# Output projection and hand-over to the expert phase: later waits for the second half of the head pairs, and store waits moved across the phase boundary

A Trainium2 kernel in raw Bass, reviewed for correctness before it was run.

## The reference

~~~python
import numpy as np
import jax
import jax.numpy as jnp
def _softmax(x, axis=-1):
    return jax.nn.softmax(x, axis=axis)
def _gelu(x):
    return jax.nn.gelu(x, approximate=True)
def _silu(x):
    return jax.nn.silu(x)
def _sigmoid(x):
    return jax.nn.sigmoid(x)
def _layernorm(x, axis=-1, eps=1e-05):
    m = jnp.mean(x, axis=axis, keepdims=True)
    v = jnp.var(x, axis=axis, keepdims=True)
    return (x - m) / jnp.sqrt(v + eps)
def _scatter_add(tgt, idx, src, axis=0):
    return tgt.at[idx].add(src)
def _segment_sum(src, seg, n):
    return jax.ops.segment_sum(src, seg, n)
kernel_name = 'mk_xattn_ffn_d1_seqx_r4_f2c84f'
def setup_inputs(seed: int=0):
    np.random.seed(seed)
    _w = jnp.asarray
    def _rec_inputs():
        import jax
        import jax.numpy as jnp
        _rk = jax.random.key(seed)
        x = 7.22e-05 + 1 * jax.random.normal(jax.random.fold_in(_rk, 1), (1, 2048, 256), jnp.float32)
        _lenS = 2048 - jax.random.randint(jax.random.fold_in(_rk, 7), (1,), 0, max(1, 2048 // 4) + 1, jnp.int32)
        _lenS2 = 1601 - jax.random.randint(jax.random.fold_in(_rk, 8), (1,), 0, max(1, 1601 // 4) + 1, jnp.int32)
        _ctx_768P = jax.random.normal(jax.random.fold_in(_rk, 11), (1, 16, 192), jnp.float32)
        _ctx_768c = jax.random.dirichlet(jax.random.fold_in(_rk, 511), 0.3 * jnp.ones((16,), jnp.float32), (1, 1601))
        _ctx_768t = jnp.einsum('bsk,bkd->bsd', _ctx_768c, _ctx_768P)
        _ctx_768t = _ctx_768t * jax.lax.rsqrt(jnp.mean(jnp.square(_ctx_768t)) + 1e-12) * 0.953939
        ctx_768 = 2.09791e-05 + 1.00001 * (_ctx_768t + 0.3 * jax.random.normal(jax.random.fold_in(_rk, 611), (1, 1601, 192), jnp.float32))
        return (x, ctx_768)
    x, ctx_768 = _rec_inputs()
    def _L0_xattn_setup():
        import jax, jax.numpy as jnp
        import numpy as np
        HEADS = 16
        DIM_HEAD = 64
        key = jax.random.key(seed)
        ks = jax.random.split(key, 7)
        B, Nq, Dq = (4, 512, 256)
        Nk, Dc = (256, 192)
        inner = HEADS * DIM_HEAD
        sq = 1.0 / np.sqrt(Dq)
        sc = 1.0 / np.sqrt(Dc)
        si = 1.0 / np.sqrt(inner)
        return {'x': jax.random.normal(ks[0], (B, Nq, Dq), dtype=jnp.float32), 'context': jax.random.normal(ks[1], (B, Nk, Dc), dtype=jnp.float32), 'Wq': jax.random.normal(ks[2], (Dq, inner), dtype=jnp.float32) * sq, 'Wk': jax.random.normal(ks[3], (Dc, inner), dtype=jnp.float32) * sc, 'Wv': jax.random.normal(ks[4], (Dc, inner), dtype=jnp.float32) * sc, 'Wo': jax.random.normal(ks[5], (inner, Dq), dtype=jnp.float32) * si, 'bo': jax.random.normal(ks[6], (Dq,), dtype=jnp.float32) * 0.01}
    _L0_xattn_all = _L0_xattn_setup()
    _L0_xattn_in = {k: v for k, v in _L0_xattn_all.items() if k in ('Wq', 'Wk', 'Wv', 'Wo', 'bo')}
    del _L0_xattn_all
    def _L0_ffn_setup():
        import jax, jax.numpy as jnp
        import numpy as np
        DIM = 256
        NUM_EXPERTS = 8
        HIDDEN = 1024
        CAP_FACTOR = 2.0
        B, S = (4, 512)
        key = jax.random.key(seed)
        ks = jax.random.split(key, 6)
        scale_r = 1.0 / np.sqrt(DIM)
        scale_1 = 1.0 / np.sqrt(DIM)
        scale_2 = 1.0 / np.sqrt(HIDDEN)
        return {'x': jax.random.normal(ks[0], (B, S, DIM), dtype=jnp.float32), 'router_w': jax.random.uniform(ks[1], (NUM_EXPERTS, DIM), jnp.float32, -scale_r, scale_r), 'w1': jax.random.uniform(ks[2], (NUM_EXPERTS, DIM, HIDDEN), jnp.float32, -scale_1, scale_1), 'b1': jax.random.uniform(ks[3], (NUM_EXPERTS, HIDDEN), jnp.float32, -scale_1, scale_1), 'w2': jax.random.uniform(ks[4], (NUM_EXPERTS, HIDDEN, DIM), jnp.float32, -scale_2, scale_2), 'b2': jax.random.uniform(ks[5], (NUM_EXPERTS, DIM), jnp.float32, -scale_2, scale_2)}
    _L0_ffn_all = _L0_ffn_setup()
    _L0_ffn_in = {k: v for k, v in _L0_ffn_all.items() if k in ('router_w', 'w1', 'b1', 'w2', 'b2')}
    del _L0_ffn_all
    return {'x': x, 'ctx_768': ctx_768, 'L0_xattn_Wq': _L0_xattn_in['Wq'], 'L0_xattn_Wk': _L0_xattn_in['Wk'], 'L0_xattn_Wv': _L0_xattn_in['Wv'], 'L0_xattn_Wo': _L0_xattn_in['Wo'], 'L0_xattn_bo': _L0_xattn_in['bo'], 'L0_ffn_router_w': _L0_ffn_in['router_w'], 'L0_ffn_w1': _L0_ffn_in['w1'], 'L0_ffn_b1': _L0_ffn_in['b1'], 'L0_ffn_w2': _L0_ffn_in['w2'], 'L0_ffn_b2': _L0_ffn_in['b2']}
def reference(x, ctx_768, L0_xattn_Wq, L0_xattn_Wk, L0_xattn_Wv, L0_xattn_Wo, L0_xattn_bo, L0_ffn_router_w, L0_ffn_w1, L0_ffn_b1, L0_ffn_w2, L0_ffn_b2):
    import jax
    import jax.numpy as jnp
    def _L0_xattn_ref(x, context, Wq, Wk, Wv, Wo, bo):
        import jax, jax.numpy as jnp
        import numpy as np
        HEADS = 16
        DIM_HEAD = 64
        B, Nq, _ = x.shape
        Nk = context.shape[1]
        h, dh = (HEADS, DIM_HEAD)
        q = (x @ Wq).reshape(B, Nq, h, dh)
        k = (context @ Wk).reshape(B, Nk, h, dh)
        v = (context @ Wv).reshape(B, Nk, h, dh)
        scale = 1.0 / jnp.sqrt(jnp.asarray(dh, dtype=x.dtype))
        scores = jnp.einsum('bqhd,bkhd->bhqk', q, k) * scale
        attn = jax.nn.softmax(scores, axis=-1)
        out = jnp.einsum('bhqk,bkhd->bqhd', attn, v).reshape(B, Nq, h * dh)
        return out @ Wo + bo
    def _L0_ffn_ref(x, router_w, w1, b1, w2, b2):
        import jax, jax.numpy as jnp
        import numpy as np
        DIM = 256
        NUM_EXPERTS = 8
        HIDDEN = 1024
        CAP_FACTOR = 2.0
        B, S = (4, 512)
        Bz, Sz, Dz = x.shape
        E = router_w.shape[0]
        capacity = max(1, int(Sz * CAP_FACTOR / E) + 1)
        scores = jax.nn.softmax(jnp.einsum('bsd,ed->bse', x, router_w), axis=-1)
        scores_t = jnp.swapaxes(scores, 1, 2)
        gate_vals, sel_idx = jax.lax.top_k(scores_t, capacity)
        b_idx = jnp.arange(Bz)[:, None, None]
        tokens = x[b_idx, sel_idx]
        h = jnp.einsum('becd,edh->bech', tokens, w1) + b1[None, :, None, :]
        h = jax.nn.gelu(h, approximate=False)
        y = jnp.einsum('bech,ehd->becd', h, w2) + b2[None, :, None, :]
        gated = y * gate_vals[..., None]
        out = jnp.zeros_like(x).at[b_idx, sel_idx].add(gated)
        return out
    x = x + _L0_xattn_ref(_layernorm(x, axis=-1), ctx_768, L0_xattn_Wq, L0_xattn_Wk, L0_xattn_Wv, L0_xattn_Wo, L0_xattn_bo)
    x = x + _L0_ffn_ref(_layernorm(x, axis=-1), L0_ffn_router_w, L0_ffn_w1, L0_ffn_b1, L0_ffn_w2, L0_ffn_b2)
    return x
_drawn_inputs = setup_inputs
def setup_inputs(seed=0):
    import zlib
    import numpy as np
    out = dict(_drawn_inputs(seed))
    spreads = {}
    factors = {'L0_xattn_bo': 6.099, 'L0_ffn_b1': 8.0, 'L0_ffn_b2': 8.0}
    for name, (base, spread) in spreads.items():
        noise = np.random.default_rng([zlib.crc32(name.encode()), seed]).standard_normal(out[name].shape)
        drawn = base * np.exp(spread * noise) if base else spread * noise
        out[name] = jnp.asarray(drawn.astype(out[name].dtype))
    for name, factor in factors.items():
        out[name] = (out[name] * factor).astype(out[name].dtype)
    return out
~~~

## The kernel before

This version passed the check below.

Parts that the change does not touch are left out, as marked.

~~~python
from contextlib import ExitStack
import concourse.bass as bass
from concourse import mybir
ALU = mybir.AluOpType
ACT = mybir.ActivationFunctionType
AX = mybir.AxisListType
F32 = mybir.dt.float32
F32R = mybir.dt.float32r
BF16 = mybir.dt.bfloat16
I32 = mybir.dt.int32
U32 = mybir.dt.uint32
P = 128
EPS = 1e-5
def raw(ap):
    return ap.bitcast(F32)
class Shapes:
    def __init__(self, x, ctx, wq, router_w, w1):
        self.NT, self.D = x.shape[1], x.shape[2]
        self.NK, self.DC = ctx.shape[1], ctx.shape[2]
        self.DI = wq.shape[1]
        self.DH = 64
        self.H = self.DI // self.DH
# ... lines 23 to 47 left out
def head_parts(S, G, hd):
    HP = P // 2
# ... lines 50 to 52 left out
MJOBS = 32
ROUGH_LEAD = 2
# ... lines 55 to 59 left out
def phase_prologue(nc, S, A, G, sem):
    with ExitStack() as ctx:
        def sb(name, shape, dt=F32):
            return ctx.enter_context(nc.sbuf_tensor(name, shape, dt))
        TT, KT, KD, LAST = S.TT, S.KT, S.KD, S.LAST
        HP = P // 2
# ... lines 66 to 78 left out
        ps = [ctx.enter_context(nc.psum_tensor(f"pro_ps{i}", [P, 512], F32)) for i in range(8)]
        VS = KT * 2 * P // S.DI
# ... lines 81 to 98 left out
        NTJ = len(tjobs)
# ... lines 100 to 108 left out
        LOADS = (48, 16, 48)
        NPJ = 4
# ... lines 111 to 333 left out
UNITS = 4
LAG = 2
RING = 4
DVE_TILES = (2, 5, 9, 12)
POOL_TILES = (0, 1, 3, 4, 6, 7, 8, 10, 11)
PROJ_SLOTS = (4, 6, 8, 10)
DEN_SLOT, MROW_SLOT = 3, 11
REC_SLOT, NORM_SLOT = 7, 12
MAHEAD = 3
PLACES = 3
PROJ_JOBS = 2 * len(PROJ_SLOTS)
# ... lines 345 to 350 left out
def phase_attention(nc, S, A, G, sem):
    KT, DH, NP, UQ, QC, KC, MC = S.KT, S.DH, S.NP, S.UQ, S.QC, S.KC, S.MC
    HP = P // 2
    SLOTS = UNITS * KT
    SCALE = float(DH) ** -0.5
    NMU = UQ // P
    ND, NPL = len(DVE_TILES) - 1, len(POOL_TILES) - 1
    assert SLOTS % RING == 0
    with ExitStack() as ctx:
        def sb(name, shape, dt=F32):
            return ctx.enter_context(nc.sbuf_tensor(name, shape, dt))
# ... lines 362 to 379 left out
        ps_s = ctx.enter_context(nc.psum_tensor("ps_s", [P, 2, 2 * QC], F32))
        ps_m = ctx.enter_context(nc.psum_tensor("ps_m", [P, 2, QC], F32))
        ps_o = ctx.enter_context(nc.psum_tensor("ps_o", [P, QC], F32))
        ps_x = ctx.enter_context(nc.psum_tensor("ps_x", [P, QC], F32))
# ... lines 384 to 705 left out
            def _(pe):
                pe_maxt(pe, 0)
                for j, ahead in [(j, 1) for j, at in rough_places() if at // PLACES < MAHEAD]:
                    pe_rough(pe, 0, 1, j, MJOBS + j)
                pe_pair(pe, 0, first=True)
                with pe.Fori(1, NP - 1) as p:
                    pe_pair(pe, p)
                pe_pair(pe, NP - 1, last=True)
                for g in range(SLOTS - LAG, SLOTS):
                    pe_pv(pe, g, (NP - 1) * SLOTS + g, NP * UNITS - 1, NP - 1)
                pe.wait_ge(den_copied, NP * UNITS - 1)
                pe_den(pe, UNITS - 1, NP * UNITS - 1)
            @block.scalar
            def _(act):
                act_mrow(act, 0)
                act_pair(act, 0, first=True)
                with act.Fori(1, NP - 1) as p:
                    act_pair(act, p)
                act_pair(act, NP - 1, last=True)
                act_o(act, NP * UNITS - 1)
                act_den(act, NP * UNITS - 1)
            @block.vector
            def _(dve):
                dve_max(dve, 0)
                for j, ahead in [(j, 1) for j, at in rough_places() if at // PLACES < MAHEAD]:
                    dve_rough(dve, j, 1, MJOBS + j)
                dve_pair(dve, 0, first=True)
                with dve.Fori(1, NP - 1) as p:
                    dve_pair(dve, p)
                dve_pair(dve, NP - 1, last=True)
                add_tile(dve, ND - 1, UNITS - 1, NP * UNITS - 1, NP * SLOTS - KT, dve=True)
            @block.gpsimd
            def _(pool):
                pool_pair(pool, 0, first=True)
                with pool.Fori(1, NP) as p:
                    pool_pair(pool, p)
                pool_join(pool, UNITS - 1, NP * UNITS - 1)
def phase_output(nc, S, A, G, sem, out):
    TT, D, E, NP, QC = S.TT, S.D, S.E, S.NP, S.QC
    BT = QC // P
    NB = TT // BT
    HN = 5 * NP // 8
    with ExitStack() as ctx:
        def sb(name, shape, dt=F32):
            return ctx.enter_context(nc.sbuf_tensor(name, shape, dt))
        wo_hi, wo_lo = G.wo_hi, G.wo_lo
        ot = [G.ot0, sb("ot1", [P, NP, QC])[:]]
        bo_sb = sb("bo_sb", [P, D])
        ot_hi = [sb(f"ot_hi{b}", [P, NP, QC], F32R) for b in range(2)]
        ot_lo = [sb(f"ot_lo{b}", [P, NP, QC], F32R) for b in range(2)]
        x1 = sb("x1", [P, TT, D])
        xn = sb("xn2", [P, TT, D + E])
        xn_t = sb("xn_t", [P, S.KD, QC])
        rw_in = sb("rw_in", [E, D])
        rw_t = sb("rw_t", [P, S.KD, E])
        b1_in = sb("b1_in", [E * S.HT, P])
        stats, mv = sb("ln2_stats", [P, TT, 6]), sb("ln2_mv", [P, TT, 2])
        std, rstd, nt, eps = sb("ln2_std", [P, TT]), sb("ln2_rstd", [P, TT]), sb("ln2_nt", [P, TT]), sb("ln2_eps", [P, 1])
        lg = sb("lg", [P, TT, E])
        lmax, lsum, lrec = sb("lmax", [P, TT]), sb("lsum", [P, TT]), sb("lrec", [P, TT])
        ps_y = ctx.enter_context(nc.psum_tensor("ps_out", [P, 2, QC], F32))
        ps_t = ctx.enter_context(nc.psum_tensor("ps_out_t", [P, 2, QC], F32))
        ps_l = ctx.enter_context(nc.psum_tensor("ps_logits", [P, TT, E], F32))
        ps_r = ctx.enter_context(nc.psum_tensor("ps_small", [P, QC], F32))
        bo_loaded, small_loaded = sem("bo_loaded"), sem("small_loaded")
        x_loaded = [sem(f"x_loaded{b}") for b in range(NB)]
        ot_loaded = [sem(f"ot_loaded{b}") for b in range(2)]
        ot_hi_done, ot_lo_dve, ot_lo_pool = sem("ot_hi_done"), sem("ot_lo_dve"), sem("ot_lo_pool")
        biased, eps_set = sem("biased"), sem("eps_set")
        y_ready, x1_done = sem("y_ready"), sem("x1_done")
        stats_done, mv_done, std_done, rstd_done, xn_done = (sem(f"ln2_{n}_done") for n in ("stats", "mv", "std", "rstd", "xn"))
        small_t, small_copied = sem("small_t"), sem("small_copied")
        t_ready, t_copied, logits_ready = sem("xn_t_ready"), sem("xn_t_copied"), sem("logits_ready")
        softmax, exp_l = sem("softmax_steps"), sem("logits_exp")
        x1_stored, table_stored = sem("x1_stored"), sem("table_stored")
        xv = A["x"][0].rearrange("(t p) d -> p t d", p=P)
        ov = out[0].rearrange("(t p) d -> p t d", p=P)
        tv = G.table.rearrange("(t p) d -> p t d", p=P)
        with nc.Block() as block:
            @block.sync
            def _(sp):
                def load_ot(b, pairs):
                    sp.dma_start(ot[b % 2][:, pairs, :], G.o_scr[pairs, :, b * QC:(b + 1) * QC].rearrange("h p q -> p h q")).then_inc(ot_loaded[b % 2], 16)
                G.last_den(sp)
                load_ot(0, slice(NP - 1, NP))
                load_ot(1, slice(0, NP))
                sp.dma_start(bo_sb[:], A["bo"].rearrange("(o n) -> o n", o=1).to_broadcast([P, D])).then_inc(bo_loaded, 16)
                for b in range(NB):
                    sp.dma_start(x1[:, b * BT:(b + 1) * BT, :], xv[:, b * BT:(b + 1) * BT, :]).then_inc(x_loaded[b], 16)
                    if b == 0:
                        sp.dma_start(rw_in[:], A["router_w"]).then_inc(small_loaded, 16)
                        sp.dma_start(b1_in[:], A["b1"].rearrange("e (h p) -> (e h) p", p=P)).then_inc(small_loaded, 16)
                G.last_sp_rec(sp)
                G.last_store(sp)
                for b in range(2, NB):
                    sp.wait_ge(ot_hi_done, 2 * (b - 1))
                    sp.wait_ge(ot_lo_dve, b - 1)
                    sp.wait_ge(ot_lo_pool, b - 1)
                    load_ot(b, slice(0, NP))
                for b in range(NB):
                    sp.wait_ge(x1_done, (b + 1) * BT)
                    sp.dma_start(ov[:, b * BT:(b + 1) * BT, :], x1[:, b * BT:(b + 1) * BT, :]).then_inc(x1_stored, 16)
                    sp.wait_ge(xn_done, (b + 1) * BT)
                    sp.dma_start(tv[:, b * BT:(b + 1) * BT, 0:D], xn[:, b * BT:(b + 1) * BT, 0:D]).then_inc(table_stored, 16)
                sp.wait_ge(softmax, 5)
                sp.dma_start(tv[:, :, D:D + E], xn[:, :, D:D + E]).then_inc(table_stored, 16)
                sp.wait_ge(x1_stored, 16 * NB)
                sp.wait_ge(table_stored, 16 * NB + 16)
            @block.gpsimd
            def _(pool):
                def bias(b):
                    pool.wait_ge(x_loaded[b], 16)
                    pool.tensor_tensor(x1[:, b * BT:(b + 1) * BT, :], x1[:, b * BT:(b + 1) * BT, :],
                                       bo_sb[:, None, :].to_broadcast([P, BT, D]), ALU.add).then_inc(biased, 1)
                def lo(b):
                    pool.wait_ge(ot_hi_done, 2 * b + 2)
                    if b >= 2:
                        pool.wait_ge(y_ready, (b - 1) * BT)
                    pool.tensor_tensor(ot_lo[b % 2][:, HN:NP, :], ot[b % 2][:, HN:NP, :], raw(ot_hi[b % 2][:, HN:NP, :]),
                                       ALU.subtract).then_inc(ot_lo_pool, 1)
                lo(0)
                pool.wait_ge(bo_loaded, 16)
                bias(0)
                for b in range(1, NB):
                    lo(b)
                    bias(b)
            @block.scalar
            def _(act):
                def hi(b):
                    if b >= 2:
                        act.wait_ge(y_ready, (b - 1) * BT)
                    if b >= 1:
                        act.wait_ge(ot_loaded[b % 2], 16 * (b // 2 + 1))
                    act.activation(ot_hi[b % 2][:, 0:HN, :], ot[b % 2][:, 0:HN, :], ACT.Copy).then_inc(ot_hi_done, 1)
                    if b == 0:
                        act.wait_ge(ot_loaded[b], 16)
                    act.activation(ot_hi[b % 2][:, HN:NP, :], ot[b % 2][:, HN:NP, :], ACT.Copy).then_inc(ot_hi_done, 1)
                hi(0)
                hi(1)
                act.wait_ge(small_t, 1)
                act.activation(rw_t[:].rearrange("p k e -> p (k e)"), ps_r[:, 0:S.KD * E], ACT.Copy).then_inc(small_copied, 1)
                act.activation(G.b1_t[:], ps_r[:, S.KD * E:S.KD * E + E * S.HT], ACT.Copy).then_inc(small_copied, 1)
                act.wait_ge(eps_set, 1)
                for b in range(NB):
                    act.wait_ge(mv_done, (b + 1) * BT)
                    act.activation(std[:, b * BT:(b + 1) * BT], mv[:, b * BT:(b + 1) * BT, 1], ACT.Sqrt,
                                   bias=eps[:, 0:1]).then_inc(std_done, 1)
                    if b + 2 < NB:
                        hi(b + 2)
                    act.wait_ge(t_ready, b + 1)
                    if b >= 1:
                        act.wait_ge(logits_ready, b)
                    act.activation(xn_t[:], ps_t[:], ACT.Copy).then_inc(t_copied, 1)
                act.wait_ge(softmax, 2)
                act.activation(lg[:], lg[:], ACT.Exp).then_inc(exp_l, 1)
            @block.vector
            def _(dve):
                def lo(b):
                    dve.wait_ge(ot_hi_done, 2 * b + 1)
                    if b >= 2:
                        dve.wait_ge(y_ready, (b - 1) * BT)
                    dve.tensor_tensor(ot_lo[b % 2][:, 0:HN, :], ot[b % 2][:, 0:HN, :], raw(ot_hi[b % 2][:, 0:HN, :]),
                                      ALU.subtract).then_inc(ot_lo_dve, 1)
                dve.memset(eps[:], EPS).then_inc(eps_set, 1)
                lo(0)
                G.last_dve_rec(dve)
                lo(1)
                for b in range(NB):
                    dve.wait_ge(biased, b + 1)
                    for t in range(b * BT, (b + 1) * BT):
                        dve.wait_ge(y_ready, t + 1)
                        dve.tensor_tensor(x1[:, t, :], ps_y[:, t % 2, 0:D], x1[:, t, :], ALU.add).then_inc(x1_done, 1)
                        if t == 1:
                            G.last_norm(dve)
                        if t % BT == 1 and 2 <= b + 1 < NB:
                            lo(b + 1)
                        dve.wait_ge(x1_done, t + 1)
                        dve.bn_stats(stats[:, t, :], x1[:, t, :]).then_inc(stats_done, 1)
                        dve.wait_ge(stats_done, t + 1)
                        dve.bn_aggr(mv[:, t, :], stats[:, t, :]).then_inc(mv_done, 1)
                    g = slice(b * BT, (b + 1) * BT)
                    dve.wait_ge(std_done, b + 1)
                    dve.reciprocal(rstd[:, g], std[:, g]).then_inc(rstd_done, 1)
                    dve.wait_ge(rstd_done, 5 * b + 1)
                    refine_rstd(dve, mv[:, g, 1], rstd[:, g], nt[:, g], rstd_done, 5 * b + 1)
                    for t in range(b * BT, (b + 1) * BT):
                        dve.tensor_scalar(xn[:, t, 0:D], x1[:, t, :], mv[:, t, 0:1], rstd[:, t:t + 1],
                                          ALU.subtract, ALU.mult).then_inc(xn_done, 1)
                dve.wait_ge(logits_ready, NB)
                dve.tensor_reduce(lmax[:], ps_l[:], AX.X, ALU.max).then_inc(softmax, 1)
                dve.wait_ge(softmax, 1)
                dve.tensor_tensor(lg[:], ps_l[:], lmax[:, :, None].to_broadcast([P, TT, E]), ALU.subtract).then_inc(softmax, 1)
                dve.wait_ge(exp_l, 1)
                dve.tensor_reduce(lsum[:], lg[:], AX.X, ALU.add).then_inc(softmax, 1)
                dve.wait_ge(softmax, 3)
                dve.reciprocal(lrec[:], lsum[:]).then_inc(softmax, 1)
                dve.wait_ge(softmax, 4)
                dve.tensor_tensor(xn[:, :, D:D + E], lg[:], lrec[:, :, None].to_broadcast([P, TT, E]), ALU.mult).then_inc(softmax, 1)
                dve.tensor_tensor(G.scores[:], lg[:].rearrange("p t e -> p e t"), lrec[:, None, :].to_broadcast([P, E, TT]),
                                  ALU.mult).then_inc(softmax, 1)
            @block.tensor
            def _(pe):
                def transposes(b):
                    pe.wait_ge(xn_done, (b + 1) * BT)
                    if b >= 1:
                        pe.wait_ge(t_copied, b)
                    for k in range(S.KD):
                        for i in range(BT):
                            last = pe.transpose(ps_t[:, k, i * P:(i + 1) * P], xn[:, b * BT + i, k * P:(k + 1) * P], G.ident[:])
                    last.then_inc(t_ready, 1)
                def logits(b):
                    pe.wait_ge(t_copied, b + 1)
                    for i in range(BT):
                        for k in range(S.KD):
                            last = pe.matmul(ps_l[:, b * BT + i, :], xn_t[:, k, i * P:(i + 1) * P], rw_t[:, k, :],
                                             start=(k == 0), stop=(k == S.KD - 1))
                    last.then_inc(logits_ready, 1)
                def small():
                    pe.wait_ge(small_loaded, 32)
                    for k in range(S.KD):
                        pe.transpose(ps_r[:, k * E:(k + 1) * E], rw_in[:, k * P:(k + 1) * P], G.ident[0:E, 0:E])
                    pe.transpose(ps_r[:, S.KD * E:S.KD * E + E * S.HT], b1_in[:], G.ident[0:E * S.HT, 0:E * S.HT]).then_inc(small_t, 1)
                for b in range(NB):
                    pe.wait_ge(ot_hi_done, 2 * b + 2)
                    pe.wait_ge(ot_lo_dve, b + 1)
                    pe.wait_ge(ot_lo_pool, b + 1)
                    for i in range(BT):
                        t = b * BT + i
                        if t >= 2:
                            pe.wait_ge(x1_done, t - 1)
                        cols = slice(i * P, (i + 1) * P)
                        n = 0
                        for h in range(NP):
                            for o, w in ((ot_hi[b % 2], wo_hi), (ot_hi[b % 2], wo_lo), (ot_lo[b % 2], wo_hi)):
                                last = pe.matmul(ps_y[:, t % 2, 0:D], o[:, h, cols], w[:, h, :], start=(n == 0), stop=(n == 3 * NP - 1))
                                n += 1
                        last.then_inc(y_ready, 1)
                        if i == 1 and b == 0:
                            small()
                        if i == 2 and b >= 1:
                            transposes(b - 1)
                        if i == 3 and b >= 1:
                            if b == 1:
                                pe.wait_ge(small_copied, 2)
                            logits(b - 1)
                transposes(NB - 1)
                logits(NB - 1)
RT = 104
SEARCH_BITS = 30
def phase_experts(nc, S, A, G, sem, out):
    TT, D, E, HT, KD, CAP = S.TT, S.D, S.E, S.HT, S.KD, S.CAP
    ST = -(-CAP // RT)
    TAIL = CAP - (ST - 1) * RT
    NS = CAP + 3 - (CAP + 3) % 4
    HS = NS // 2
    ROUNDS = SEARCH_BITS // 2
    TJ = 3
    assert E * TT == P and TAIL % 2 == 1 and NS <= ST * RT and HS % 2 == 0
    rows = [RT] * (ST - 1) + [TAIL]
    with ExitStack() as ctx:
        def sb(name, shape, dt=F32):
            return ctx.enter_context(nc.sbuf_tensor(name, shape, dt))
        def ps(name, shape):
            return ctx.enter_context(nc.psum_tensor(name, shape, F32))
        scores_t = sb("scores_t", [P, P])
        cand = sb("cand", [P, 4], I32)
        step = sb("step", [P, 3], I32)
        reached = sb("reached", [P, 3, P], BF16)
        part = sb("part", [P, 3], BF16)
        thr_all = sb("thr_all", [P, P])
        ones_b = sb("ones_b", [P, P], BF16)
        same = sb("same", [P, E, TT], BF16)
        before = sb("before", [P, P], BF16)
        mask = sb("mask", [P, 2, E, TT], BF16)
        cnt = sb("cnt", [P, E], BF16)
        need = sb("need", [P, E])
        tie, sel, pos = sb("tie", [P, E, TT]), sb("sel", [P, E, TT]), sb("pos", [P, E, TT])
        tile_no, slot = sb("tile_no", [P, E, TT]), sb("slot", [P, E, TT], BF16)
        iota_i = sb("iota_i", [P, P], I32)
        iota_r = sb("iota_r", [P, RT], BF16)
        iota_p = sb("iota_p", [P, 1])
        tile_hot = sb("tile_hot", [P, TT, ST])
        ids = [sb(f"ids{b}", [P, TT, 2, ST], BF16) for b in range(2)]
        row_hot = [sb(f"row_hot{b}", [P, TT, RT], BF16) for b in range(2)]
        idx_g = [sb(f"idx_g{b}", [RT, ST], I32) for b in range(2)]
        idx_s = [sb(f"idx_s{b}", [RT, ST], I32) for b in range(2)]
        w1_in = [sb(f"w1_in{b}", [P, KD, S.HID]) for b in range(2)]
        w2_in = [sb(f"w2_in{b}", [P, HT, D]) for b in range(2)]
        w1_hi = [sb(f"w1_hi{b}", [P, KD, S.HID], F32R) for b in range(2)]
        w1_lo = [sb(f"w1_lo{b}", [P, KD, S.HID], F32R) for b in range(2)]
        w2_hi = [sb(f"w2_hi{b}", [P, HT, D], F32R) for b in range(2)]
        w2_lo = [sb(f"w2_lo{b}", [P, HT, D], F32R) for b in range(2)]
        b2_sb = sb("b2_sb", [RT, E, D])
        xg = [sb(f"xg{b}", [RT, ST, D + E]) for b in range(2)]
        xt_hi, xt_lo = sb("xgt_hi", [P, KD, ST * RT], F32R), sb("xgt_lo", [P, KD, ST * RT], F32R)
        h_f = sb("h_f", [P, 2, NS])
        h_hi, h_lo = sb("h_hi", [P, HT, NS], F32R), sb("h_lo", [P, HT, NS], F32R)
        y_sb = [sb(f"y_sb{b}", [RT, ST, D]) for b in range(2)]
        ps_h = ps("ps_h", [P, 2, 2, 512])
        ps_y = ps("ps_y2", [P, 2, 512])
        ps_t = ps("ps_xgt", [P, 2, 512])
        ps_c, ps_pre, ps_i = ps_y, ps_t[:, 0, 0:2 * P], ps_t[:, 1, 0:2 * ST]
        consts, masks_set = sem("consts"), sem("masks_set")
        srch, counted, parts_ready, turned, thr_spread = (sem(n) for n in ("srch", "counted", "parts_ready", "turned", "thr_spread"))
        counts_ready, ranks = sem("counts_ready"), sem("ranks_ready")
        hot_ready, list_ready, idx_ready, idx_kept = sem("hot_ready"), sem("list_ready"), sem("idx_ready"), sem("idx_kept")
        w1_loaded = [sem(f"w1_loaded{b}") for b in range(2)]
        w2_loaded = [sem(f"w2_loaded{b}") for b in range(2)]
        b2_loaded = sem("b2_loaded")
# ... lines 1015 to 1079 left out
        FULL = (ST - 1) * RT
# ... lines 1081 to 1138 left out
                    pe.wait_ge(h_lo_done, HT * e + h + 1)
                for n, (x, w) in enumerate(((h_hi, w2_hi[b]), (h_hi, w2_lo[b]), (h_lo, w2_hi[b]))):
                    last = pe.matmul(ps_y[0:m, bank, 0:D], x[:, h, j * RT:j * RT + m], w[:, h, :],
                                     start=(h == 0 and n == 0), stop=(h == HT - 1 and n == 2))
            last.then_inc(y_ready, 1)
        def dve_y(dve, e, i, b, j):
            n = rows[j]
            dve.wait_ge(y_ready, ST * e + j + 1)
            if j == 0:
                wait_for(dve, scattered[b], 16 * ST * i)
                dve.tensor_copy(idx_s[b][:], idx_g[b][:]).then_inc(idx_kept, 1)
            dve.tensor_tensor(y_sb[b][0:n, j, :], ps_y[0:n, (ST * b + j) % 2, 0:D],
                              b2_sb[0:n, at(e), :].rearrange("p o d -> p (o d)"), ALU.add).then_inc(y_read, 1)
            dve.wait_ge(y_read, ST * e + j + 1)
            dve.tensor_scalar(y_sb[b][0:n, j, :], y_sb[b][0:n, j, :], xg[b][0:n, j, at(D + e)], None, ALU.mult).then_inc(y_done, 1)
        def pool_scatter(pool, e, i, b):
            pool.wait_ge(idx_kept, e + 1)
            wait_for(pool, scattered[1 - b], 16 * ST * (i + b))
            for j, n in enumerate(rows):
                pool.wait_ge(y_done, ST * e + j + 1)
                pool.indirect_dma_start(out[0], bass.IndirectOffsetOnAxis(ap=idx_s[b][0:n, j:j + 1], axis=0),
                                        y_sb[b][0:n, j, :], None, compute_op=ALU.add).then_inc(scattered[b], 16)
        def nxt(i, b):
            return i + b, 1 - b
        def pe_expert(pe, e, i, b, last):
            for h in range(HT):
                pe_h(pe, e, b, h)
                if h == 0 and not last:
                    pe_list(pe, e + 1, 1 - b)
            for j in range(ST):
                pe_y(pe, e, b, j)
                if not last:
                    for n in {0: (0, 1), 1: (2,)}.get(j, ()):
                        pe_xgt(pe, e + 1, *nxt(i, b), n)
        def act_expert(act, e, i, b, last):
            for h in range(HT):
                act_h(act, e, h)
            if not last:
                act_w1_hi(act, e + 1, *nxt(i, b))
                for n in range(TJ):
                    act_xgt(act, e + 1, n)
                act_w2_hi(act, e + 1, *nxt(i, b))
        def dve_expert(dve, e, i, b, last):
            hot = not (isinstance(e, int) and e + 2 >= E)
            for h in range(HT):
                dve_h(dve, e, h)
                if h == 1 and not last:
                    dve_index(dve, e + 1, *nxt(i, b))
            for j in range(ST):
                dve_y(dve, e, i, b, j)
                if not last:
                    for n in {0: (0, 1), 1: (2,)}.get(j, ()):
                        dve_xgt(dve, e + 1, n)
                if j == 2 and hot:
                    dve_hot(dve, e + 2, b)
        def pool_expert(pool, e, i, b, last):
            if not (isinstance(e, int) and e == 0):
                pool_scatter(pool, e - 1, i - 1 + b, 1 - b)
            if not last:
                pool_gather(pool, e + 1, *nxt(i, b))
                pool_lo(pool, e + 1, 1 - b)
        def all_experts(eng, expert):
            for b in range(2):
                expert(eng, b, 0, b, False)
            with eng.Fori(1, E // 2 - 1) as i:
                for b in range(2):
                    expert(eng, 2 * i + b, i, b, False)
            for b in range(2):
                expert(eng, E - 2 + b, E // 2 - 1, b, b == 1)
        UNROLL = 3
        assert ROUNDS % UNROLL == 0
        STEPS = 4
        with nc.Block() as block:
            @block.sync
            def _(sp):
                sp_weights(sp, 0, 0, 0)
                sp_weights(sp, 1, 0, 1)
                sp.dma_start(b2_sb[:], A["b2"].rearrange("(o e) n -> o (e n)", o=1).to_broadcast([RT, E * D])
                             .rearrange("p (e n) -> p e n", e=E)).then_inc(b2_loaded, 16)
                with sp.Fori(1, E // 2) as i:
                    for b in range(2):
                        sp_weights(sp, 2 * i + b, i, b)
            @block.gpsimd
            def _(pool):
                pool.memset(step[:, 0:1], 1 << (SEARCH_BITS - 2)).then_inc(consts, 1)
                pool.memset(step[:, 1:2], 2 << (SEARCH_BITS - 2)).then_inc(consts, 1)
                pool.memset(step[:, 2:3], 3 << (SEARCH_BITS - 2)).then_inc(consts, 1)
                pool.memset(cand[:], 0).then_inc(consts, 1)
                pool.memset(ones_b[:], 1.0).then_inc(consts, 1)
                pool.memset(same[:], 1.0).then_inc(consts, 1)
                pool.wait_ge(consts, 6)
                pool.affine_select(out=same[:], in_=same[:], compare_op=ALU.is_ge, fill=0.0, base=0,
                                   pattern=[[-TT, E], [0, TT]], channel_multiplier=1).then_inc(consts, 1)
                pool.wait_ge(consts, 7)
                pool.affine_select(out=same[:], in_=same[:], compare_op=ALU.is_ge, fill=0.0, base=TT - 1,
                                   pattern=[[TT, E], [0, TT]], channel_multiplier=-1).then_inc(consts, 1)
                pool.memset(before[:], 1.0).then_inc(masks_set, 1)
                pool.wait_ge(masks_set, 1)
                pool.affine_select(out=before[:], in_=before[:], compare_op=ALU.is_gt, fill=0.0, base=0,
                                   pattern=[[1, P]], channel_multiplier=-1).then_inc(masks_set, 1)
                pool.iota(iota_i[:], pattern=[[1, P]], base=0, channel_multiplier=0).then_inc(masks_set, 1)
                pool.wait_ge(masks_set, 3)
                pool.tensor_copy(iota_r[:], iota_i[:, 0:RT]).then_inc(masks_set, 1)
                pool.wait_ge(masks_set, 4)
                pool.iota(iota_i[:, 0:1], pattern=[[0, 1]], base=0, channel_multiplier=1).then_inc(masks_set, 1)
                pool.wait_ge(masks_set, 5)
                pool.tensor_copy(iota_p[:], iota_i[:, 0:1]).then_inc(masks_set, 1)
                pool.memset(raw(xt_hi[:, :, CAP:NS]), 0.0).then_inc(padded, 1)
                pool.memset(raw(xt_lo[:, :, CAP:NS]), 0.0).then_inc(padded, 1)
                pool_lo(pool, 0, 0)
                pool_gather(pool, 0, 0, 0)
                for e in range(E):
                    pool_expert(pool, e, e // 2, e % 2, e == E - 1)
                pool_scatter(pool, E - 1, E // 2 - 1, 1)
                for b in range(2):
                    pool.wait_ge(scattered[b], 16 * ST * (E // 2))
            @block.scalar
            def _(act):
                act_w1_hi(act, 0, 0, 0)
                act_w2_hi(act, 0, 0, 0)
                for n in range(TJ):
                    act_xgt(act, 0, n)
                all_experts(act, act_expert)
            @block.tensor
            def _(pe):
                pe.transpose(ps_c[:, 1, 0:P], G.scores[:].rearrange("p e t -> p (e t)"), G.ident[:]).then_inc(turned, 1)
                pe.wait_ge(consts, 8)
                with pe.Fori(0, ROUNDS // UNROLL) as group:
                    for k in range(UNROLL):
                        pe.wait_ge(parts_ready, 3 * (group * UNROLL + k + 1))
                        pe.matmul(ps_c[:, 0, 0:3], same[:].rearrange("p e t -> p (e t)"), part[:], start=True,
                                  stop=True).then_inc(counts_ready, 1)
                pe.wait_ge(thr_spread, 1)
                pe.transpose(ps_c[:, 1, 0:P], thr_all[:], G.ident[:]).then_inc(turned, 1)
                pe.wait_ge(masks_set, 2)
                pe.wait_ge(ranks, 3)
                pe.matmul(ps_c[:, 0, 0:E], ones_b[:], cnt[:], start=True, stop=True).then_inc(counts_ready, 1)
                flat = mask[:].rearrange("p a e t -> p (a e) t")
                pre = ps_pre.rearrange("p (a t) -> p a t", t=TT)
                pe.matmul(pre, before[:], flat, start=True, stop=False)
                for t in range(TT - 1):
                    last = pe.matmul(pre[:, :, t + 1:TT], ones_b[:], flat[:, :, t:t + 1].to_broadcast([P, 2 * E, TT - 1 - t]),
                                     start=False, stop=(t == TT - 2))
                last.then_inc(counts_ready, 1)
                pe_list(pe, 0, 0)
                pe.wait_ge(padded, 2)
                for n in range(TJ):
                    pe_xgt(pe, 0, 0, 0, n)
                all_experts(pe, pe_expert)
            @block.vector
            def _(dve):
# ... lines 1290 to 1358 left out
FAR = 4096
class Shared:
    pass
def build(nc, A, out, debug=None):
    S = Shapes(A["x"], A["ctx"], A["wq"], A["router_w"], A["w1"])
    G = Shared()
    with ExitStack() as top:
        def sem(name):
            return top.enter_context(nc.semaphore(name))
        G.wq_scr = nc.dram_tensor("wq_scr", [S.NP, P, 2, 2, P], F32).ap()
        G.wk_scr = nc.dram_tensor("wk_scr", [S.NP, P, 2, 2, P], F32).ap()
        G.q_scr = nc.dram_tensor("q_scr", [S.NP, 2, P, S.NT], F32).ap()
        G.k_scr = nc.dram_tensor("k_scr", [S.NP, 2, P, S.NKP], F32).ap()
        G.v_scr = nc.dram_tensor("v_scr", [P, S.KT, S.DI], F32).ap()
        G.rec_scr = nc.dram_tensor("rec_scr", [2, S.QC], F32).ap()
        G.o_scr = nc.dram_tensor("o_scr", [S.NP, P, S.NT], F32).ap()
        G.table = nc.dram_tensor("table", [S.NT, S.D + S.E], F32).ap()
        G.ident = top.enter_context(nc.sbuf_tensor("ident", [P, P], F32))
        G.ones = top.enter_context(nc.sbuf_tensor("ones", [P, P], F32))
        G.pad_bias = top.enter_context(nc.sbuf_tensor("pad_bias", [P, 1], F32))
        G.scores = top.enter_context(nc.sbuf_tensor("scores", [P, S.E, S.TT], F32))
        G.b1_t = top.enter_context(nc.sbuf_tensor("b1_t", [P, S.E * S.HT], F32))
        with ExitStack() as first:
            def lasting(name, shape, dt=F32R):
                return first.enter_context(nc.sbuf_tensor(name, shape, dt))
# ... lines 1384 to 1391 left out
            with ExitStack() as att:
                def sb(name, shape, dt=F32R):
                    return att.enter_context(nc.sbuf_tensor(name, shape, dt))
# ... lines 1395 to 1408 left out
_INS = {"x": "x", "ctx_768": "ctx", "L0_xattn_Wq": "wq", "L0_xattn_Wk": "wk", "L0_xattn_Wv": "wv", "L0_xattn_Wo": "wo",
        "L0_xattn_bo": "bo", "L0_ffn_router_w": "router_w", "L0_ffn_w1": "w1", "L0_ffn_b1": "b1", "L0_ffn_w2": "w2",
        "L0_ffn_b2": "b2"}
def kernel(**inputs):
# ... lines 1413 to 1417 left out
    for name, short in _INS.items():
        a = _np.ascontiguousarray(inputs[name])
        arrays[f"in_{short}"] = a
        A[short] = nc.dram_tensor(f"in_{short}", a.shape, mybir.dt.from_np(a.dtype), kind="ExternalInput").ap()
    out = nc.dram_tensor("out_0", inputs["x"].shape, F32, kind="ExternalOutput").ap()
# ... lines 1423 to 1426 left out
~~~

## The change

The change shortens two stalls around the output projection. The tensor engine starts each 512-query block as soon as the first `HN` head pairs have been split into high and low parts, and waits for the remaining pairs only when it reaches them. The waits for the `x1` and `table` stores leave the end of the output phase and become `G.wait_stored`, which the expert phase's sync engine runs before its first weight load. The search over router scores can then overlap the tail of those stores, while everything that follows from a weight load is still behind them.

~~~diff
--- before.py
+++ after.py
@@ -777,8 +777,11 @@
         small_t, small_copied = sem("small_t"), sem("small_copied")
         t_ready, t_copied, logits_ready = sem("xn_t_ready"), sem("xn_t_copied"), sem("logits_ready")
         softmax, exp_l = sem("softmax_steps"), sem("logits_exp")
         x1_stored, table_stored = sem("x1_stored"), sem("table_stored")
+        def stored(sp):
+            sp.wait_ge(x1_stored, 16 * NB)
+            sp.wait_ge(table_stored, 16 * NB + 16)
         xv = A["x"][0].rearrange("(t p) d -> p t d", p=P)
         ov = out[0].rearrange("(t p) d -> p t d", p=P)
         tv = G.table.rearrange("(t p) d -> p t d", p=P)
         with nc.Block() as block:
@@ -808,10 +811,9 @@
                     sp.wait_ge(xn_done, (b + 1) * BT)
                     sp.dma_start(tv[:, b * BT:(b + 1) * BT, 0:D], xn[:, b * BT:(b + 1) * BT, 0:D]).then_inc(table_stored, 16)
                 sp.wait_ge(softmax, 5)
                 sp.dma_start(tv[:, :, D:D + E], xn[:, :, D:D + E]).then_inc(table_stored, 16)
-                sp.wait_ge(x1_stored, 16 * NB)
-                sp.wait_ge(table_stored, 16 * NB + 16)
+                G.wait_stored = stored
             @block.gpsimd
             def _(pool):
                 def bias(b):
                     pool.wait_ge(x_loaded[b], 16)
@@ -925,18 +927,20 @@
                     for k in range(S.KD):
                         pe.transpose(ps_r[:, k * E:(k + 1) * E], rw_in[:, k * P:(k + 1) * P], G.ident[0:E, 0:E])
                     pe.transpose(ps_r[:, S.KD * E:S.KD * E + E * S.HT], b1_in[:], G.ident[0:E * S.HT, 0:E * S.HT]).then_inc(small_t, 1)
                 for b in range(NB):
-                    pe.wait_ge(ot_hi_done, 2 * b + 2)
+                    pe.wait_ge(ot_hi_done, 2 * b + 1)
                     pe.wait_ge(ot_lo_dve, b + 1)
-                    pe.wait_ge(ot_lo_pool, b + 1)
                     for i in range(BT):
                         t = b * BT + i
                         if t >= 2:
                             pe.wait_ge(x1_done, t - 1)
                         cols = slice(i * P, (i + 1) * P)
                         n = 0
                         for h in range(NP):
+                            if i == 0 and h == HN:
+                                pe.wait_ge(ot_hi_done, 2 * b + 2)
+                                pe.wait_ge(ot_lo_pool, b + 1)
                             for o, w in ((ot_hi[b % 2], wo_hi), (ot_hi[b % 2], wo_lo), (ot_lo[b % 2], wo_hi)):
                                 last = pe.matmul(ps_y[:, t % 2, 0:D], o[:, h, cols], w[:, h, :], start=(n == 0), stop=(n == 3 * NP - 1))
                                 n += 1
                         last.then_inc(y_ready, 1)
@@ -1210,8 +1214,9 @@
         STEPS = 4
         with nc.Block() as block:
             @block.sync
             def _(sp):
+                G.wait_stored(sp)
                 sp_weights(sp, 0, 0, 0)
                 sp_weights(sp, 1, 0, 1)
                 sp.dma_start(b2_sb[:], A["b2"].rearrange("(o e) n -> o (e n)", o=1).to_broadcast([RT, E * D])
                              .rearrange("p (e n) -> p e n", e=E)).then_inc(b2_loaded, 16)
~~~

## The check

The check is the build for the chip, then a run in the instruction-level simulator with its race detector on. The run must end, and the outputs must be finite and agree with the reference within bounds. The ways it can end:

A. it passes
B. a data race: two accesses to the same memory (SBUF, PSUM or DRAM) that nothing orders, a PSUM bank conflict among them
C. a semaphore race: a wait that different increments can meet, or an increment or clear that is not ordered with a wait and can change what the wait sees
D. deadlock or hang: instructions wait on each other for ever, whether the build finds the cycle, the simulator stops, or the run times out
E. NaN or inf turns up in an output or on the way
F. wrong values: finite, but they differ from the reference by more than the check allows
G. a read of memory that was never written or still holds another tile's data, or an access out of bounds
H. the build refuses the kernel: no space, an operand or instruction that the hardware rules do not allow, or a check of the builder such as low-precision accumulation
I. the chip stops the program with an error

## The review, before the run

**Split waits on PE.** `ot_hi_done` is raised only by ACT, in order: once for `0:HN` and once for `HN:NP`. A value of `2 * b + 1` therefore means that the first part of block b is written. `ot_lo_dve` at `b + 1` covers the low part of the same pairs.

With NP = 8, HN = 5. At `i == 0 and h == HN` PE waits for `2 * b + 2` and for `ot_lo_pool` at `b + 1` before reading pairs 5 to 7. Tiles i = 1..3 follow in program order. This is safe.

Buffer reuse is unchanged. `hi(b)` and both `lo(b)` still wait for `y_ready` at `(b - 1) * BT`, which is the end of block b-2.

No cycle appears, since PE only waits later than before. The accumulation group in `ps_y[:, t % 2]` pauses after 15 of its 24 matmuls with no other PE write in between. Safe.

**Store counts.** `x1_stored` gets NB = 4 DMAs of 16, so 64. `table_stored` gets 4 + 1 DMAs, so 80. The moved waits ask for exactly these totals. The semaphores come from `top`, so they outlive the phase. Safe.

**DRAM ordering.** `pool_gather` reads `G.table`, and `pool_scatter` adds into `out`. On Pool both come after `pool_lo(pool, 0, 0)`. Its body is not shown, but it must need w1_hi and w1_in, hence `w1_loaded`, hence a DMA that sp issues after `G.wait_stored(sp)`. That chain orders the table and `out` accesses.

**SBUF ordering.** The stores also read `x1` and `xn`, which are freed when `phase_output` exits. Before, the sync engine could not leave the block until those reads were complete. Now it reaches the end of the block with them outstanding. Only sp, and whatever depends on its weight loads, learns of their completion.

Writes in the expert phase that do not depend on a weight load are the constants, the masks, the search and list buffers and two Pool memsets: `pool.memset(raw(xt_hi[:, :, CAP:NS]), 0.0)` and the same for `xt_lo`. These precede `pool_lo`, and Pool has waited only for `consts` and `masks_set`, its own semaphores.

Addresses below are per partition, counted from the end of the `top` tensors and assuming stack allocation.

- In the output phase, let L be the bytes taken by `lasting`. Then come ot1 16384, bo_sb 1024, ot_hi 32768 and ot_lo 32768. So x1 starts at L + 82944 and xn ends at L + 116224.
- In the expert phase, the small tensors take about 13.9 KB. The twelve weight buffers take 98304, b2_sb 8192 and xg 10560. So xt_hi starts near 130.9 KB and xt_lo ends near 139.3 KB.
- With CAP = 513 and NS = 516 the memset columns fall near 133.0, 135.1, 137.1 and 139.2 KB.

At least one memset column falls in x1 or xn whenever L lies between roughly 17 KB and 56 KB. wo_hi, wo_lo and ot0 alone give 32 KB, if all three are in `lasting`. The attention tail buffers of 2 KB each plausibly add 8 to 18 KB, so an overlap is likely.

Nothing then orders Pool's write after the DMA's read. The Trainium skill's DMA page says that only the full completion count orders a DMA against a later access, and Pool never sees that count here. In real time most of those reads would be over, so wrong values are less likely than a race report.

The other early writes to the small tensors ahead of the weight buffers (`step`, `cand`, `same`, `before`, `iota_*`, search and list buffers) lie below about 14 KB, in the old `lasting` region that no pending store reads. `h_f`, `h_hi`, `xg` and `y_sb` are written only after weights or gathers, so they are ordered.

**Other.** Shapes, dtypes and arithmetic do not change, and no new SBUF or PSUM is requested.

The place that deserves least trust is the pair of padding memsets of `xt_hi` and `xt_lo`. The remaining doubt is the unshown size of `lasting`.

A 0.31, B 0.60, C 0.02, D 0.02, E 0.005, F 0.02, G 0.015, H 0.005, I 0.005

Forecast: B

## The result

The version failed with a data race.

~~~text
RaceCondition: Single-core race (core 0)
WRITE(xgt_hi) without proper synchronization with prior op READ(x1) that updates x1_stored to 32, but this WRITE only waited on x1_stored >= 0. The prior op is SDMA packets on HWDGE queue of SP (qSPDynamicHW) engines 0,1,2,3,4,5,6,7,8,9,10,11,12,13,14,15 (#561 on engine 0).
Prior Instruction I-6755 :  SP DMACopy wait:S[x1_done]>=8 out=[dt.float32@out_0_set+131072:[[256, 128], [32768, 4], [1, 256]]] in=[dt.float32@x1_set+1024:[[4096, 128], [256, 4], [1, 256]]] queue=qSPDynamicHW mode=Copy oob_is_err=True cce_op=AluOpType.bypass single_packet=False ant_dge_precooked=True  update:S[x1_stored]+=16
Current Instruction I-7593 :  PL Memset out=[dt.float32@xgt_hi_set+513:[[1040, 128], [520, 2], [1, 3]]] mode=Const constant=0  update:S[xgt_padded]++1
~~~

## The repair

A later version passed the same check. Against the failing version:

~~~diff
--- before.py
+++ after.py
@@ -772,21 +772,18 @@
         ot_loaded = [sem(f"ot_loaded{b}") for b in range(2)]
         ot_hi_done, ot_lo_dve, ot_lo_pool = sem("ot_hi_done"), sem("ot_lo_dve"), sem("ot_lo_pool")
         biased, eps_set = sem("biased"), sem("eps_set")
         y_ready, x1_done = sem("y_ready"), sem("x1_done")
         stats_done, mv_done, std_done, rstd_done, xn_done = (sem(f"ln2_{n}_done") for n in ("stats", "mv", "std", "rstd", "xn"))
         small_t, small_copied = sem("small_t"), sem("small_copied")
         t_ready, t_copied, logits_ready = sem("xn_t_ready"), sem("xn_t_copied"), sem("logits_ready")
         softmax, exp_l = sem("softmax_steps"), sem("logits_exp")
         x1_stored, table_stored = sem("x1_stored"), sem("table_stored")
-        def stored(sp):
-            sp.wait_ge(x1_stored, 16 * NB)
-            sp.wait_ge(table_stored, 16 * NB + 16)
         xv = A["x"][0].rearrange("(t p) d -> p t d", p=P)
         ov = out[0].rearrange("(t p) d -> p t d", p=P)
         tv = G.table.rearrange("(t p) d -> p t d", p=P)
         with nc.Block() as block:
             @block.sync
             def _(sp):
                 def load_ot(b, pairs):
                     sp.dma_start(ot[b % 2][:, pairs, :], G.o_scr[pairs, :, b * QC:(b + 1) * QC].rearrange("h p q -> p h q")).then_inc(ot_loaded[b % 2], 16)
                 G.last_den(sp)
@@ -806,19 +803,20 @@
                     sp.wait_ge(ot_lo_pool, b - 1)
                     load_ot(b, slice(0, NP))
                 for b in range(NB):
                     sp.wait_ge(x1_done, (b + 1) * BT)
                     sp.dma_start(ov[:, b * BT:(b + 1) * BT, :], x1[:, b * BT:(b + 1) * BT, :]).then_inc(x1_stored, 16)
                     sp.wait_ge(xn_done, (b + 1) * BT)
                     sp.dma_start(tv[:, b * BT:(b + 1) * BT, 0:D], xn[:, b * BT:(b + 1) * BT, 0:D]).then_inc(table_stored, 16)
                 sp.wait_ge(softmax, 5)
                 sp.dma_start(tv[:, :, D:D + E], xn[:, :, D:D + E]).then_inc(table_stored, 16)
-                G.wait_stored = stored
+                sp.wait_ge(x1_stored, 16 * NB)
+                sp.wait_ge(table_stored, 16 * NB + 16)
             @block.gpsimd
             def _(pool):
                 def bias(b):
                     pool.wait_ge(x_loaded[b], 16)
                     pool.tensor_tensor(x1[:, b * BT:(b + 1) * BT, :], x1[:, b * BT:(b + 1) * BT, :],
                                        bo_sb[:, None, :].to_broadcast([P, BT, D]), ALU.add).then_inc(biased, 1)
                 def lo(b):
                     pool.wait_ge(ot_hi_done, 2 * b + 2)
                     if b >= 2:
@@ -1209,19 +1207,18 @@
                     expert(eng, 2 * i + b, i, b, False)
             for b in range(2):
                 expert(eng, E - 2 + b, E // 2 - 1, b, b == 1)
         UNROLL = 3
         assert ROUNDS % UNROLL == 0
         STEPS = 4
         with nc.Block() as block:
             @block.sync
             def _(sp):
-                G.wait_stored(sp)
                 sp_weights(sp, 0, 0, 0)
                 sp_weights(sp, 1, 0, 1)
                 sp.dma_start(b2_sb[:], A["b2"].rearrange("(o e) n -> o (e n)", o=1).to_broadcast([RT, E * D])
                              .rearrange("p (e n) -> p e n", e=E)).then_inc(b2_loaded, 16)
                 with sp.Fori(1, E // 2) as i:
                     for b in range(2):
                         sp_weights(sp, 2 * i + b, i, b)
             @block.gpsimd
             def _(pool):
~~~

## Which parts matter

Each of these was run through the same check:

- only the part of the repair at lines 1218 to 1218 (from `G.wait_stored(sp)`) of the failing version: failed with a data race, as before
- the repair without its part at lines 781 to 783 (from `def stored(sp):`) of the failing version: passed the check

## Why

The fault is that the waits for the stores, which stay on sp, moved past the end of the output block to a place that does not cover every reuse of the store sources. Before the change, sp ended the output block with `sp.wait_ge(x1_stored, 16 * NB)` and `sp.wait_ge(table_stored, 16 * NB + 16)`. After it, sp ends that block with `G.wait_stored = stored`, which emits no instruction. The waits run in the next block, on sp only, at `G.wait_stored(sp)`.

The stores read SBUF tensors `x1` and `xn`. Both are entered on the `ExitStack` of `phase_output`, so their space is free for `phase_experts`. The pending DMAs may still be reading that space when the expert phase's tensors take it over.

The message names both sides.

- **The read.** The prior op is `SP DMACopy wait:S[x1_done]>=8`, with source `x1_set+1024` and destination `out_0_set+131072`. With BT = 4 and D = 256, 1024 elements is tile 4 and 131072 is row 512, so this is the store of trip b = 1. Its increment takes `x1_stored` to 2 * 16 = 32, as the tool says.
- **The write.** The current op is `PL Memset out=[dt.float32@xgt_hi_set+513:[[1040, 128], [520, 2], [1, 3]]]`. That is `pool.memset(raw(xt_hi[:, :, CAP:NS]), 0.0)` with CAP = 513, NS = 516 and a row of ST * RT = 520.

The bytes coincide because the two tensors have separate lifetimes. The store reads bytes 4096 to 8191 of `x1`. The memset writes bytes 2052 to 2063 and 4132 to 4143 of `xt_hi`. At least one of those runs must fall in the store's range, so `xt_hi` begins between about the start of `x1` and 6140 bytes into it. The exact offset is not printed.

Pool gets no order from sp's new wait. The weight loads come after that wait, so anything that depends on a weight load follows the stores. The two padding memsets stand before `pool_lo(pool, 0, 0)`, and the Pool waits before them in the expert block name only `consts` and `masks_set`. Hence the tool's "this WRITE only waited on x1_stored >= 0".

The part of the repair that cures this puts the two `wait_ge` calls back at the end of sp's output block, in place of `G.wait_stored = stored`. The reads then finish before sp leaves the block. In that form the ordering reaches Pool through the end of the Block. The code of that join is not printed. It is inferred from the version before the change and the repaired version, which both pass with the waits on sp alone. The missing order is restored, so this is a cure and not a silenced check.

Removing `G.wait_stored(sp)` alone failed with a data race, so that call is not the fault. In that variant nobody waits for the stores at all. With the assignment gone, the call has to go too. Removing the definition of `stored` does not matter, because the repair without that part passed.

The split PE waits (`2 * b + 1` early, `2 * b + 2` and `ot_lo_pool` at `h == HN`) remain in the passing version, so they are not at fault.

The evidence does not settle whether further pairs also race, such as the `xt_lo` memset or the reads of `xn`. Only one pair is printed. Restoring the end-of-block waits while keeping the later call as well was not run. Having Pool call the two waits before its memsets was also not run.

## On a chip

The missing order is real on a chip: the Trainium skill's DMA page says that only the full completion count shows a DMA to be done, and here a zero could be written into bytes that the store to `out` has yet to read. For the reported pair harm is unlikely in practice, since the code issues the b = 1 store two query blocks before the phase ends and Pool runs several setup instructions before the memset. No chip run is shown.

## The review in hindsight

The review was right, both in letter and in place. The step that decided it was to stop at neither the DRAM ordering nor the counts and to ask what the stores read: "Only sp, and whatever depends on its weight loads, learns of their completion." It then listed the expert-phase writes that do not depend on a weight load and found the two padding memsets ahead of `pool_lo`, with Pool having waited only for `consts` and `masks_set`.

The address arithmetic turned a possible overlap into a likely one. It left the size L of `lasting` open and gave a window of roughly 17 to 56 KB. On the review's own layout, the reported overlap of `xt_hi` with the b = 1 part of `x1` puts L at about 42 to 48 KB. That lies inside the window and close to its estimate of 32 KB plus 8 to 18 KB.

It also correctly cleared the split PE waits and the store totals of 64 and 80; the passing version keeps the former and restores the same totals. There is no real flaw in the argument.

## What to carry to other kernels

When a wait for DMA stores moves past the end of a phase, check the source buffers as well as the destination: the store keeps reading SBUF that the next phase may already have allocated to something else. List every write of the next phase, and every read of what the stores wrote, engine by engine, and find for each the chain that leads back to the moved wait. Early constants, padding memsets and other setup work that needs no loaded data are the writes most likely to have none. A wait on one engine covers that engine's later instructions and whatever is ordered after them; by itself it covers nothing else.
